# A change to a kernel

A Trainium2 kernel in raw Bass. Each change is traced through the code before it is run; then its result is given, and at the end why.

## The inputs

From the reference program:

~~~python
kernel_name = 'mk_decoder_preln_d1_seqx_r8_ea71b9'
~~~

The reference program's inputs, by name, type and shape:

~~~text
x: float32 [16, 128, 256]
fside_S2_0: float32 [128]
ctx_2048: float32 [16, 128, 256]
L0_attn_Wq: float32 [256, 256]
L0_attn_bq: float32 [256]
L0_attn_Wk: float32 [256, 256]
L0_attn_bk: float32 [256]
L0_attn_Wv: float32 [256, 256]
L0_attn_bv: float32 [256]
L0_attn_Wo: float32 [256, 256]
L0_attn_bo: float32 [256]
L0_xattn_k: float32 [16, 256]
L0_ffn_gate_w: float32 [16, 256]
L0_ffn_expert_gate_up: float32 [16, 352, 256]
L0_ffn_expert_down: float32 [16, 256, 176]
L0_ffn_shared_gate_up: float32 [1408, 256]
L0_ffn_shared_down: float32 [256, 704]
L0_ffn_shared_gate_vec: float32 [1, 256]
~~~

## The kernel

This version passes the check below. Parts that the changes do not touch are left out, as marked.

~~~python
from contextlib import ExitStack
import numpy as np
import concourse.bass as bass
from concourse import mybir
ALU = mybir.AluOpType
ACT = mybir.ActivationFunctionType
F32 = mybir.dt.float32
F16 = mybir.dt.float16
BF16 = mybir.dt.bfloat16
X = mybir.AxisListType.X
P = 128
E = 256
KC = E // P
HEADS, HD = 16, 16
GROUPS, SIDE = 16, 8
EXPERTS, TOP, INTER, SHARED = 16, 4, 176, 704
CHUNK = 512
# ... lines 18 to 21 left out
UNITS = KC + DT * E // UNIT
RING = 4
WS = 64.0
# ... lines 25 to 31 stand in the diff
def tiles(c):
    return [min(P, width(c) - t) for t in range(0, width(c), P)]
def segments(c):
    bounds = [(0, SHARED, EXPERTS)] + [(SHARED + e * INTER, SHARED + (e + 1) * INTER, e) for e in range(EXPERTS)]
    at, end = c * CHUNK, c * CHUNK + width(c)
# ... lines 37 to 39 left out
        self.b, self.half, self.par = b, half, par
def numbered(b):
    return Row(b, b // 2, b % 2)
class Signal:
    def __init__(self, sem, per):
        self.sem, self.per = sem, per
    def value(self, row, k=None, back=0):
        k = self.per if k is None else k
        return row.b * self.per + (k - back * self.per)
    def wait(self, eng, row, k=None, back=0):
        if isinstance(row.b, int) and row.b < back:
# ... lines 51 to 57 stand in the diff
        def sb(name, shape, dt=F32):
            return stack.enter_context(nc.sbuf_tensor(name, shape, dt))
        def sem(name):
            return stack.enter_context(nc.semaphore(name))
        def signal(name, per=1):
            return Signal(sem(name), per)
        wa = [sb(f"w_attn_{n}", [P, KC, AW], F16) for n in ("hi", "lo")]
# ... lines 65 to 84 stand in the diff
        var = [sb(f"ln_var{n}", [P, 1]) for n in range(3)]
        rstd = [sb(f"ln_rstd{n}", [P, 1]) for n in range(3)]
# ... lines 87 to 96 stand in the diff
        pT = [sb(f"probs_t_{n}", [P, 4, 4, P], F16) for n in ("hi", "lo")]
        mx = sb("row_neg_max", [P, 4, 4])
# ... lines 99 to 105 stand in the diff
        z = scratch[:, 2048:3072]
        sk1, sk2, o2, o2f = (scratch[:, n:n + E].rearrange("p (c n) -> p c n", c=KC)
                             for n in range(3072, 4096, E))
        kvh = [sb(f"kv_{n}", [P, KC, GROUPS, SIDE * SIDE], F16) for n in ("hi", "lo")]
        sks = sb("skip_sum", [P, KC, GROUPS])
        skc = sb("skip_out", [P, KC, P])
        places = stage[:].rearrange("p r n -> p (r n)")
        late = iter(np.cumsum([0, E, E, CHUNK, CHUNK, CHUNK, CHUNK]).tolist())
        def take(n, dt=F32):
            at = next(late)
# ... lines 116 to 135 left out
        def bank(name):
            return stack.enter_context(nc.psum_tensor(name, [P, 512], F32))
        pg, pu, ph, pacc = bank("ps_gate"), bank("ps_up"), bank("ps_inner_t"), bank("ps_out")
        pf = stack.enter_context(nc.psum_tensor("ps_front", [P, 4, 512], F32))
# ... lines 140 to 144 left out
        s_c = [sem(f"ctx_loaded{i}") for i in range(2)]
# ... lines 146 to 149 left out
        s_once = sem("constants_set")
# ... lines 151 to 155 left out
        xb_ready = signal("x_plus_bias_ready")
# ... lines 157 to 173 stand in the diff
        probs_T = signal("probs_transposed", 4)
# ... lines 175 to 178 left out
        o_ready = signal("attn_out_ready")
# ... lines 180 to 187 stand in the diff
        sk_mul = signal("skip_multiplied", 2)
# ... lines 189 to 191 left out
        gated = signal("conv_gated", 4)
        gsum = signal("conv_summed", 4)
        o2_ready = signal("conv_out_ready")
# ... lines 195 to 219 left out
        ring = lambda g: pf[:, g, :]
        def products(first, last):
            terms = ((0, 0), (0, 1), (1, 0))
            return [(a, b, first and n == 0, last and n == 2) for n, (a, b) in enumerate(terms)]
        ATT, MIX, MOE = 0, 1, 2
        def step(eng, att, mix, moe, prev, pieces, gate, turn, up, down, finish, fill=None):
            rows = (att, mix, moe)
# ... lines 227 to 248 left out
        def steps(eng, *fns, prepare=None):
# ... lines 250 to 265 left out
            turn, down, finish = fns[2], fns[4], fns[5]
# ... lines 267 to 273 stand in the diff
                return wgu[half][:, c, n].rearrange("p s n -> p (s n)")
            return wd[half][:, c].rearrange("p t n -> p (t n)")
        def wait_apart(eng, *waits):
            values = [v if isinstance(v, int) else eng.to_reg(v) for _, v in waits]
            eng.wait_ge(s_const, NCONST)
            for (semaphore, _), value in zip(waits, values):
                eng.wait_ge(semaphore, value)
# ... lines 281 to 283 left out
        def _(sp):
            def load_x(row):
                if not (isinstance(row.b, int) and row.b < 2):
                    wait_apart(sp, (normed[0].sem, normed[0].value(row, back=2)),
                               (xb_ready.sem, xb_ready.value(row, back=2)))
# ... lines 289 to 303 stand in the diff
            sp.dma_start(stage_a[:, AW:KC * AW], w_attn[:, AW:KC * AW]).then_inc(s_wa[1], 16)
# ... lines 305 to 307 left out
            for u in range(NC * UNITS):
                if u == RING:
                    sp.wait_ge(s_wa_lo, KC)
                    sp.dma_start(scratch[:], toep).then_inc(s_toep, 16)
# ... lines 312 to 335 left out
        def _(pe):
            def t_norm(pe, row):
                normed[0].wait(pe, row)
                lhs_lo.wait(pe, row, back=1)
                for c in range(KC):
                    last = nc.tensor.transpose(ring(3)[:, c * P:(c + 1) * P], xn[0][:, c * P:(c + 1) * P], id_sb[:])
                last.then_inc(xn_T.sem, 1)
            def project_qk(pe, row):
# ... lines 344 to 385 stand in the diff
                def piece(pe, row):
                    exped.wait(pe, row, g + 1)
                    if g < 2:
                        exped.wait(pe, row, g + 3)
                    else:
                        pT_lo.wait(pe, row, g - 1)
                    for s in range(4):
                        last = nc.tensor.transpose(ring(2 + g % 2)[:, s * P:(s + 1) * P], sm[:, g, s, :], id_sb[:])
                    last.then_inc(probs_T.sem, 1)
                return piece
            def attend(pe, row):
                pT_hi.wait(pe, row)
                pT_lo.wait(pe, row)
# ... lines 399 to 405 stand in the diff
                last.then_inc(av_ready.sem, 1)
# ... lines 407 to 411 left out
            def out_proj(pe, row):
                lhs_hi.wait(pe, row, 2)
                lhs_lo.wait(pe, row, 2)
                for kc in range(KC):
                    for a, b, first, end in products(kc == 0, kc == KC - 1):
# ... lines 417 to 438 stand in the diff
                            pe.wait_ge(s_t_lo, 1)
                    else:
                        gated.wait(pe, row, 2)
                    for h in range(8 * half, 8 * half + 8):
                        to = ring(h // 4 % 2)[:, (h % 4) * P:(h % 4) * P + P]
# ... lines 444 to 457 left out
            def t_norm3(pe, row):
# ... lines 459 to 462 left out
            def router(pe, row):
# ... lines 464 to 506 left out
            def down(pe, row, c):
# ... lines 508 to 511 left out
                for t, n in enumerate(tiles(c)):
                    for a, b, first, end in products(c == 0 and t == 0, c == NC - 1 and t == len(tiles(c)) - 1):
                        last = nc.tensor.matmul(pacc[:, 0:E], hT[a][0:n, t, :], wd[b][0:n, c, t, :],
                                                start=first, stop=end)
# ... lines 516 to 528 stand in the diff
            def lhs_split(n):
                def piece(act, row):
                    (xn_T, o_T)[n].wait(act, row)
                    if n == 0:
                        wo_ready.wait(act, row, back=1)
                    else:
                        v_ready.wait(act, row)
# ... lines 536 to 552 stand in the diff
                nc.scalar.activation(v_sb[0][:, :, 0:HD], v_f[:], ACT.Copy).then_inc(v_hi.sem, 1)
            def exp_probs(g):
                def piece(act, row):
                    maxed.wait(act, row, g + 1)
                    probs_T.wait(act, row, g + 1, back=1)
                    for s in range(4):
                        last = nc.scalar.activation(sm[:, g, s, :], ring(2 + g % 2)[:, s * P:(s + 1) * P],
                                                    ACT.Exp, bias=mx[:, g, s:s + 1])
                    last.then_inc(exped.sem, 1)
                return piece
            def copy_probs(g):
                def piece(act, row):
                    probs_T.wait(act, row, g + 1)
                    av_ready.wait(act, row, back=1)
                    nc.scalar.activation(pT[0][:, g, :, :].rearrange("p s n -> p (s n)"), ring(2 + g % 2),
                                         ACT.Copy).then_inc(pT_hi.sem, 1)
                return piece
            def split_kv(half):
                def piece(act, row):
                    kv_ready.wait(act, row, half + 1)
                    conv_ready.wait(act, row, half + 1, back=1)
                    groups = slice(8 * half, 8 * half + 8)
# ... lines 575 to 587 stand in the diff
                    up_ready.wait(act, row, back=2)
                nc.scalar.activation(xT[row.par][0][:].rearrange("p c n -> p (c n)"), ring(1)[:, 0:E],
                                     ACT.Copy).then_inc(xT_hi.sem, 1)
# ... lines 591 to 619 left out
            for kc in range(KC):
                act.wait_ge(s_wa[kc], 16)
                nc.scalar.activation(wa[0][:, kc, :], stage_a[:, kc * AW:(kc + 1) * AW], ACT.Copy,
                                     scale=WS).then_inc(s_wa_hi, 1)
            def split_toeplitz(act):
                act.wait_ge(s_toep, 16)
                nc.scalar.activation(toep_w[0][:].rearrange("p g c n -> p (g c n)"), scratch[:], ACT.Copy,
                                     scale=WS).then_inc(s_t_hi, 1)
            def prepare(act, u):
                if u == TOEP_AT:
                    split_toeplitz(act)
                c, n = divmod(u, UNITS)
                act.wait_ge(s_stage[u % RING], 16 * (u // RING + 1))
# ... lines 633 to 643 stand in the diff
        def _(dve):
            def norm(n, src_of, ready, used):
                def stats(dve, row):
                    ready(dve, row)
                    nc.vector.bn_stats(st6[n][:], src_of(row)).then_inc(ln_step[n].sem, 1)
                    wait_apart(dve, (ln_step[n].sem, ln_step[n].value(row, 1)))
                    nc.vector.bn_aggr(mv[n][:], st6[n][:]).then_inc(ln_step[n].sem, 1)
                    ln_step[n].wait(dve, row, 2)
                    nc.vector.tensor_scalar(var[n][:], mv[n][:, 1:2], EPS, None, ALU.add)\
                        .then_inc(ln_step[n].sem, 1)
                def result(dve, row):
                    rstd_ready[n].wait(dve, row)
                    used.wait(dve, row, back=1)
                    nc.vector.tensor_scalar(xn[n][:], src_of(row), mv[n][:, 0:1], rstd[n][:],
                                            ALU.subtract, ALU.mult).then_inc(normed[n].sem, 1)
# ... lines 659 to 665 stand in the diff
                    lhs_hi.wait(dve, row, n + 1)
                    nc.vector.tensor_tensor(tT[1][:].rearrange("p c n -> p (c n)"), ring(3)[:, 0:E],
                                            tT[0][:].rearrange("p c n -> p (c n)"), ALU.subtract)\
                        .then_inc(lhs_lo.sem, 1)
                return piece
# ... lines 671 to 677 stand in the diff
                v_hi.wait(dve, row)
                nc.vector.tensor_tensor(v_sb[1][:, :, 0:HD], v_f[:], v_sb[0][:, :, 0:HD], ALU.subtract)\
                    .then_inc(v_lo.sem, 1)
            def split_probs(g):
                def piece(dve, row):
                    pT_hi.wait(dve, row, g + 1)
                    nc.vector.tensor_tensor(pT[1][:, g, :, :].rearrange("p s n -> p (s n)"), ring(2 + g % 2),
# ... lines 685 to 707 stand in the diff
                    nc.vector.tensor_reduce(mx[:, g, :], ring(2 + g % 2).rearrange("p (s n) -> p s n", n=P), X,
                                            ALU.max, negate=True).then_inc(maxed.sem, 1)
                return piece
# ... lines 711 to 726 left out
            def skip_sum(dve, row):
# ... lines 728 to 732 left out
            def gate_conv(half, c):
                def piece(dve, row):
                    k = 2 * half + c
                    conv_ready.wait(dve, row, half + 1)
                    if k > 0:
                        gsum.wait(dve, row, k)
                    else:
                        gsum.wait(dve, row, back=1)
                        o2_ready.wait(dve, row, back=1)
# ... lines 742 to 748 stand in the diff
                    gated.wait(dve, row, k + 1)
                    nc.vector.tensor_reduce(o2[:, c, half * 64:half * 64 + 64],
                                            z[:, k % 2 * 512:k % 2 * 512 + 512].rearrange("p (n i) -> p n i", i=SIDE),
                                            X, ALU.add).then_inc(gsum.sem, 1)
                return piece
            def residual2(dve, row):
                o2_T.wait(dve, row)
                if not (isinstance(row.b, int) and row.b < 2):
                    dve.wait_ge(s_y[row.par], row.half * 16)
                nc.vector.scalar_tensor_tensor(out=x2[row.par][:], in0=ring(0)[:, 0:E], scalar=1.0 / WS, in1=x1[:],
                                               op0=ALU.mult, op1=ALU.add).then_inc(x2_ready.sem, 1)
            def moe_x_lo(dve, row):
# ... lines 761 to 807 left out
            def up(dve, row, c):
# ... lines 809 to 817 left out
                for lo, hi, e in segments(c):
                    last = nc.vector.scalar_tensor_tensor(
# ... lines 820 to 822 left out
            def finish(dve, row):
                down_done.wait(dve, row)
                nc.vector.scalar_tensor_tensor(out=x2[row.par][:], in0=pacc[:, 0:E], scalar=1.0 / WS,
                                               in1=x2[row.par][:], op0=ALU.mult, op1=ALU.add)\
# ... lines 827 to 837 stand in the diff
                dve.wait_ge(s_wa_hi, kc + 1)
                nc.vector.scalar_tensor_tensor(out=wa[1][:, kc, :], in0=stage_a[:, kc * AW:(kc + 1) * AW],
                                               scalar=WS, in1=wa[0][:, kc, :], op0=ALU.mult,
                                               op1=ALU.subtract).then_inc(s_wa_lo, 1)
            def split_toeplitz(dve):
                dve.wait_ge(s_t_hi, 1)
                nc.vector.scalar_tensor_tensor(out=toep_w[1][:].rearrange("p g c n -> p (g c n)"), in0=scratch[:],
                                               scalar=WS, in1=toep_w[0][:].rearrange("p g c n -> p (g c n)"),
                                               op0=ALU.mult, op1=ALU.subtract).then_inc(s_t_lo, 1)
            def prepare(dve, u):
# ... lines 848 to 851 left out
                nc.vector.scalar_tensor_tensor(out=unit_of(1, c, n), in0=stage[:, u % RING], scalar=WS,
                                               in1=unit_of(0, c, n), op0=ALU.mult, op1=ALU.subtract)\
                    .then_inc(s_w_lo, 1)
# ... lines 855 to 869 stand in the diff
        def _(pool):
            def add_bias(pool, row):
# ... lines 872 to 899 stand in the diff
                def piece(pool, row):
                    kv_hi.wait(pool, row, half + 1)
                    groups = slice(8 * half, 8 * half + 8)
                    nc.gpsimd.tensor_tensor(kvh[1][:, :, groups, :], kv[:, :, groups, :], kvh[0][:, :, groups, :],
                                            ALU.subtract).then_inc(kv_lo.sem, 1)
# ... lines 905 to 911 stand in the diff
                                        ALU.mult).then_inc(sk_mul.sem, 1)
            def skip_out(pool, row):
# ... lines 914 to 920 stand in the diff
                gsum.wait(pool, row)
                sk_out.wait(pool, row)
                o2_T.wait(pool, row, back=1)
                nc.gpsimd.tensor_tensor(o2f[:], o2[:], skc[:], ALU.add).then_inc(o2_ready.sem, 1)
            def root(n):
                def piece(pool, row):
                    ln_step[n].wait(pool, row)
                    nc.gpsimd.tensor_tensor(rstd[n][:], var[n][:], minus_half[:], ALU.pow)\
                        .then_inc(rstd_ready[n].sem, 1)
# ... lines 930 to 941 stand in the diff
    exps = -np.arange(0, HD, 2, dtype=np.float32) / np.float32(HD)
# ... lines 943 to 951 stand in the diff
    return {
# ... lines 953 to 966 stand in the diff
    ups = np.concatenate([sgu[SHARED:], egu[:, INTER:].reshape(-1, E)])
    downs = np.concatenate([sd.T, ed.transpose(0, 2, 1).reshape(-1, E)])
# ... lines 969 to 973 left out
    return np.concatenate([gu, dn], axis=1).reshape(NCHUNK * UNITS, P, UNIT)
def toeplitz(k):
# ... lines 976 to 996 stand in the diff
    nc = bacc.Bacc("TRN2", target_bir_lowering=False, num_devices=1)
# ... lines 998 to 1005 left out
~~~

## The check

Each version is built for the chip and then run in the instruction-level simulator with its race detector on. The run must end, and the outputs must be finite and agree with the reference within bounds. A version can fail by a data race, a semaphore race, a deadlock, NaN or inf, wrong values, a read of memory that it has not written, or a refusal by the build. The simulator fills memory that was never written with NaN and refuses most reads of bytes that still belong to an earlier tile. The race detector takes semaphore waits and drains, with what follows from them, as order. Queue order serves between TensorE's matmuls and transposes, except in the row-tile case below; on another engine it does not order a compute instruction's write after an earlier compute instruction's read, whatever the distance. It also counts as data races, when nothing orders them, two engines on one PSUM bank and 32-partition quadrant, reads included; two matmuls from different row tiles of one tiling mode into one bank and quadrant; and two Pool instructions in which different Q7 cores both read or both write the same 16 partitions, the cores being counted from each operand's start partition. A wait on an engine's compute instruction covers its earlier compute instructions. Most reads of SBUF or PSUM bytes last written under another tensor's name are refused, padding included.

## Change 1, to the kernel above

~~~diff
--- before.py
+++ after.py
@@ -25,7 +25,8 @@
 SILU = 0.5 / (WS * WS)
 EPS = 1e-5
 NEG = -1e30
-QK, V0, O0, R0, NR = 8 * P, 8 * P, 8 * P + E, 8 * P + 2 * E, EXPERTS + 1
+V0, O0, R0, NR = 2 * E, 3 * E, 4 * E, EXPERTS + 1
+ROWS = 64
 AW = R0 + 20
 def width(c):
     return min(CHUNK, INNER - c * CHUNK)
@@ -51,7 +52,7 @@
             return
         eng.wait_ge(self.sem, self.value(row, k, back))
 def build(nc, x, ctx_in, w_attn, w_moe, toep, bias_qk, bias_v, bias_o, skip,
-          trig, causal, ident, halves, out):
+          trig, causal, ident, out):
     NB = x.shape[0]
     stack = ExitStack()
     with stack:
@@ -65,20 +66,20 @@
         wgu = [sb(f"w_gate_up_{n}", [P, NCHUNK, KC, 2, CHUNK], F16) for n in ("hi", "lo")]
         wd = [sb(f"w_down_{n}", [P, NCHUNK, DT, E], F16) for n in ("hi", "lo")]
         toep_w = [sb(f"toeplitz_{n}", [P, GROUPS, 2, P], F16) for n in ("hi", "lo")]
-        bqk_sb = sb("bias_qk_sb", [P, 8])
+        bqk_sb = sb("bias_qk_sb", [P, 2 * E])
         bv_sb = sb("bias_v_sb", [P, E])
         bo_sb = sb("bias_o_sb", [P, E])
         skip_sb = sb("skip_sb", [P, P])
         skip64 = sb("skip_scaled_once", [P, P])
-        trig_sb = sb("trig_sb", [P, 2, 2, P])
+        trig_sb = sb("trig_sb", [P, 2, 2, HD])
         causal_sb = sb("causal_sb", [P, P])
         causal_b = sb("causal_bf16", [P, P], BF16)
         id_b = sb("identity_bf16", [P, P], BF16)
         id_sb = sb("identity", [P, P])
-        halves_sb = sb("halves_sb", [P, 2])
+        id_h = sb("identity_fp16", [P, P], F16)
         stage = sb("stage_moe", [P, RING, UNIT])
         x_sb = [sb(f"x_sb{i}", [P, E]) for i in range(2)]
-        c_sb = [sb(f"ctx_sb{i}", [P, E]) for i in range(2)]
+        c_sb = [sb(f"ctx_t_sb{i}", [P, KC, P]) for i in range(2)]
         xb = sb("x_plus_bias", [P, E])
         st6 = [sb(f"ln_stats{n}", [P, 6]) for n in range(3)]
         mv = [sb(f"ln_mean_var{n}", [P, 2]) for n in range(3)]
@@ -87,10 +88,11 @@
         xn = [sb(f"x_norm{n}", [P, E]) for n in range(3)]
         minus_half = sb("minus_half", [P, 1])
         tT = [sb(f"lhs_t_{n}", [P, KC, P], F16) for n in ("hi", "lo")]
-        qkb = sb("qk_biased", [P, 8, P])
-        qk = sb("qk_cos_then_roped", [P, 2, 2, P])
-        rs = sb("rope_sin", [P, 2, 2, P])
-        kmask = sb("k_by_parity", [P, 2, KC, P])
+        qkb = sb("qk_biased", [P, 2, HEADS, HD])
+        qk = sb("qk_cos_then_roped", [P, 2, HEADS, HD])
+        rs = sb("rope_sin", [P, 2, HEADS, HD])
+        terms = [sb(f"{n}_terms", [P, HEADS, ROWS], F16) for n in "qk"]
+        termT = [sb(f"{n}_terms_t", [P, HEADS // 2, P], F16) for n in "qk"]
         v_f = sb("v_biased", [P, HEADS, HD])
         v_sb = [sb(f"v_{n}", [P, HEADS, HD + 1], F16) for n in ("hi", "lo")]
         sm = sb("probs", [P, 4, 4, P])
@@ -99,7 +101,7 @@
         rsum = sb("softmax_recip", [P, HEADS])
         o_sb = sb("attn_out", [P, E])
         x1 = sb("x1", [P, E])
-        vcT = sb("v_ctx_t", [P, 2, KC, P])
+        vT = sb("v_t", [P, KC, P])
         scratch = sb("scratch", [P, 2 * GROUPS * P])
         stage_a = scratch[:, 0:KC * AW]
         kv = scratch[:, 0:2048].rearrange("p (c h n) -> p c h n", c=KC, h=GROUPS)
@@ -157,17 +159,20 @@
         xn_T = signal("xn_transposed")
         lhs_hi = signal("lhs_hi", 2)
         lhs_lo = signal("lhs_lo", 2)
-        q_ready = signal("q_projected")
-        k_ready = signal("k_projected")
+        qk_ready = signal("qk_projected")
         v_ready = signal("v_projected")
-        qk_biased = signal("qk_biased", 2)
+        qk_biased = signal("qk_biased")
         v_done = signal("v_done")
         v_hi = signal("v_hi")
         v_lo = signal("v_lo")
-        cos_done = signal("cos_done", 2)
-        sin_done = signal("sin_done", 2)
-        roped = signal("roped", 2)
-        k_masked = signal("k_masked")
+        cos_done = signal("cos_done")
+        sin_done = signal("sin_done")
+        roped = signal("roped")
+        term_hi = signal("qk_term_hi", 2)
+        term_lo = signal("qk_term_lo", 2)
+        terms_T = signal("qk_transposed", 2)
+        qT_ready = signal("q_t_ready")
+        kT_ready = signal("k_t_ready")
         scored = signal("scored", 2)
         maxed = signal("maxed", 4)
         exped = signal("exped", 4)
@@ -180,8 +185,8 @@
         o_T = signal("attn_out_transposed")
         wo_ready = signal("wo_ready")
         x1_ready = signal("x1_ready")
-        vc_T = signal("v_ctx_transposed")
-        vc_ready = signal("v_ctx_ready")
+        v_T = signal("v_transposed")
+        vT_ready = signal("v_t_ready")
         kv_ready = signal("kv_ready", 2)
         kv_hi = signal("kv_hi", 2)
         kv_lo = signal("kv_lo", 2)
@@ -267,7 +272,7 @@
             turn(eng, numbered(NB - 1), NC - 1)
             down(eng, numbered(NB - 1), NC - 1)
             finish(eng, numbered(NB - 1))
-        NCONST = 16 * 8
+        NCONST = 16 * 7
         TOEP_AT = 5
         def unit_of(half, c, n):
             if n < KC:
@@ -289,15 +294,14 @@
                 sp.dma_start(x_sb[row.par][:], x[row.b]).then_inc(s_x[row.par], 16)
             def load_ctx(row):
                 if not (isinstance(row.b, int) and row.b < 2):
-                    wait_apart(sp, (vc_T.sem, vc_T.value(row, back=2)))
+                    wait_apart(sp, (o2_ready.sem, o2_ready.value(row, back=2)))
                 sp.dma_start(c_sb[row.par][:], ctx_in[row.b]).then_inc(s_c[row.par], 16)
             def store_row(row):
                 wait_apart(sp, (y_ready.sem, y_ready.value(row)))
                 sp.dma_start(out[row.b], x2[row.par][:]).then_inc(s_y[row.par], 16)
-            for dst, src in ((id_sb, ident), (bqk_sb, bias_qk), (trig_sb, trig), (causal_sb, causal),
-                             (halves_sb, halves)):
+            for dst, src in ((id_sb, ident), (trig_sb, trig), (causal_sb, causal)):
                 sp.dma_start(dst[:], src).then_inc(s_const, 16)
-            for dst, src in ((bv_sb, bias_v), (bo_sb, bias_o), (skip_sb, skip)):
+            for dst, src in ((bqk_sb, bias_qk), (bv_sb, bias_v), (bo_sb, bias_o), (skip_sb, skip)):
                 sp.dma_start(dst[:], src.partition_broadcast(P)).then_inc(s_const, 16)
             sp.dma_start(stage_a[:, 0:AW], w_attn[:, 0:AW]).then_inc(s_wa[0], 16)
             load_x(numbered(0))
@@ -344,42 +348,48 @@
                 lhs_hi.wait(pe, row, 1)
                 lhs_lo.wait(pe, row, 1)
                 x1_ready.wait(pe, row, back=1)
-                for side, ready in ((0, q_ready), (1, k_ready)):
-                    for t in range(4):
-                        col = (4 * side + t) * P
-                        for kc in range(KC):
-                            for a, b, first, end in products(kc == 0, kc == KC - 1):
-                                last = nc.tensor.matmul(ring(2 + side)[:, t * P:(t + 1) * P],
-                                                        wa[a][:, kc, col:col + P], tT[b][:, kc, :],
-                                                        start=first, stop=end)
-                    last.then_inc(ready.sem, 1)
-            def project_v(pe, row):
-                qk_biased.wait(pe, row, 1)
                 for kc in range(KC):
                     for a, b, first, end in products(kc == 0, kc == KC - 1):
-                        last = nc.tensor.matmul(ring(2)[:, 0:E], tT[a][:, kc, :], wa[b][:, kc, V0:V0 + E],
+                        last = nc.tensor.matmul(ring(2), tT[a][:, kc, :], wa[b][:, kc, 0:2 * E],
+                                                start=first, stop=end)
+                last.then_inc(qk_ready.sem, 1)
+            def project_v(pe, row):
+                lhs_hi.wait(pe, row, 1)
+                lhs_lo.wait(pe, row, 1)
+                for kc in range(KC):
+                    for a, b, first, end in products(kc == 0, kc == KC - 1):
+                        last = nc.tensor.matmul(ring(3)[:, 0:E], tT[a][:, kc, :], wa[b][:, kc, V0:V0 + E],
                                                 start=first, stop=end)
                 last.then_inc(v_ready.sem, 1)
+            def t_terms(side):
+                def piece(pe, row):
+                    term_hi.wait(pe, row, side + 1)
+                    term_lo.wait(pe, row, side + 1)
+                    qk_biased.wait(pe, row)
+                    v_done.wait(pe, row)
+                    to = ring(2 + side).bitcast(F16)
+                    for j in range(HEADS // 2):
+                        two = terms[side][:, 2 * j:2 * j + 2, :].rearrange("p h r -> p (h r)")
+                        last = nc.tensor.transpose(to[:, j * P:(j + 1) * P], two, id_h[:])
+                    last.then_inc(terms_T.sem, 1)
+                return piece
             def scores(half):
                 def piece(pe, row):
                     if half == 0:
-                        roped.wait(pe, row)
-                        k_masked.wait(pe, row)
-                        qk_biased.wait(pe, row)
-                        v_done.wait(pe, row)
+                        qT_ready.wait(pe, row)
+                        kT_ready.wait(pe, row)
                     else:
                         exped.wait(pe, row, 2)
                     for bank in (2, 3):
-                        nc.tensor.matmul(ring(bank).rearrange("p (s n) -> p s n", n=P), id_b[:], causal_b[:].rearrange("p (a n) -> p a n", a=1).broadcast_to([P, 4, P]),
+                        nc.tensor.matmul(ring(bank).rearrange("p (s n) -> p s n", n=P), id_b[:],
+                                         causal_b[:].rearrange("p (a n) -> p a n", a=1).broadcast_to([P, 4, P]),
                                          start=True, stop=False, skip_group_check=True)
-                    for c in range(KC):
-                        for e in range(2):
-                            for g in range(2 * half, 2 * half + 2):
-                                rows = slice(32 * g, 32 * g + 32)
-                                s = 2 * c + e
-                                last = nc.tensor.matmul(ring(2 + g % 2)[:, s * P:(s + 1) * P], qk[rows, 0, c, :],
-                                                        kmask[rows, e, c, :], start=False, stop=True,
-                                                        skip_group_check=True)
+                    for n in range(8):
+                        h = 8 * half + n
+                        rows = slice(h % 2 * ROWS, h % 2 * ROWS + 3 * HD)
+                        last = nc.tensor.matmul(ring(2 + n // 4)[:, n % 4 * P:(n % 4 + 1) * P],
+                                                termT[0][rows, h // 2, :], termT[1][rows, h // 2, :],
+                                                start=False, stop=True, skip_group_check=True)
                     last.then_inc(scored.sem, 1)
                 return piece
             def t_probs(g):
@@ -399,7 +409,7 @@
                 v_hi.wait(pe, row)
                 v_lo.wait(pe, row)
                 for h in range(HEADS):
-                    g, s = (h % 8) // 2, 2 * (h // 8) + h % 2
+                    g, s = divmod(h, 4)
                     for a, b, first, end in products(True, True):
                         last = nc.tensor.matmul(ring(2)[:, h * 17:h * 17 + 17], pT[a][:, g, s, :],
                                                 v_sb[b][:, h, :], start=first, stop=end)
@@ -417,22 +427,19 @@
                         last = nc.tensor.matmul(ring(2)[:, 0:E], tT[a][:, kc, :], wa[b][:, kc, O0:O0 + E],
                                                 start=first, stop=end)
                 last.then_inc(wo_ready.sem, 1)
-            def t_vc(pe, row):
+            def t_v(pe, row):
                 normed[1].wait(pe, row)
-                pe.wait_ge(s_c[row.par], row.half * 16 + 16)
                 lg_ready.wait(pe, row, back=1)
                 gth_ready.wait(pe, row, back=1)
-                for n, src in ((0, xn[1]), (1, c_sb[row.par])):
-                    for c in range(KC):
-                        at = (2 * n + c) * P
-                        last = nc.tensor.transpose(ring(0)[:, at:at + P], src[:, c * P:(c + 1) * P], id_sb[:])
-                last.then_inc(vc_T.sem, 1)
+                for c in range(KC):
+                    last = nc.tensor.transpose(ring(0)[:, c * P:(c + 1) * P], xn[1][:, c * P:(c + 1) * P], id_sb[:])
+                last.then_inc(v_T.sem, 1)
             def conv(half):
                 def piece(pe, row):
                     kv_hi.wait(pe, row, half + 1)
                     kv_lo.wait(pe, row, half + 1)
                     if half == 0:
-                        vc_ready.wait(pe, row)
+                        vT_ready.wait(pe, row)
                         xT_lo.wait(pe, row, back=1)
                         if isinstance(row.b, int) and row.b == 0:
                             pe.wait_ge(s_t_hi, 1)
@@ -516,13 +523,13 @@
                 last.then_inc(down_done.sem, 1)
             pe.wait_ge(s_const, NCONST)
             pe.wait_ge(s_wa_lo, KC)
-            pe.wait_ge(s_once, 7)
+            pe.wait_ge(s_once, 10)
             pieces = {0.3: [(MIX, attend)], 0.6: [(MIX, t_attn)], 1.3: [(MIX, out_proj), (ATT, t_norm)],
-                      2.3: [(MIX, t_vc), (ATT, project_qk)], 2.6: [(ATT, project_v)],
-                      3.3: [(ATT, scores(0))], 3.6: [(MIX, conv(0))],
+                      2.3: [(MIX, t_v), (ATT, project_qk), (ATT, project_v)],
+                      3.3: [(ATT, t_terms(0)), (ATT, t_terms(1))], 3.6: [(ATT, scores(0)), (MIX, conv(0))],
                       4.3: [(ATT, scores(1))], 4.6: [(MIX, conv(1))],
                       5.3: [(ATT, t_probs(0)), (ATT, t_probs(1))], 5.6: [(MIX, t_conv)],
-                      6.3: [(ATT, t_probs(2)), (MIX, t_norm3), (ATT, t_probs(3))], 6.6: [(MIX, router)]}
+                      6.3: [(MIX, t_norm3), (ATT, t_probs(2)), (ATT, t_probs(3))], 6.6: [(MIX, router)]}
             steps(pe, pieces, gate, turn, up, down, none)
         @block.scalar
         def _(act):
@@ -536,17 +543,21 @@
                     nc.scalar.activation(tT[0][:].rearrange("p c n -> p (c n)"), ring(3)[:, 0:E],
                                          ACT.Copy).then_inc(lhs_hi.sem, 1)
                 return piece
-            def biased(side):
+            def split_terms(side):
                 def piece(act, row):
-                    (q_ready, k_ready)[side].wait(act, row)
-                    cos_done.wait(act, row, back=1)
-                    sin_done.wait(act, row, back=1)
-                    for t in range(4):
-                        n = 4 * side + t
-                        last = nc.scalar.activation(qkb[:, n, :], ring(2 + side)[:, t * P:(t + 1) * P],
-                                                    ACT.Identity, bias=bqk_sb[:, n:n + 1], scale=1.0 / WS)
-                    last.then_inc(qk_biased.sem, 1)
-                return piece
+                    roped.wait(act, row)
+                    terms_T.wait(act, row, side + 1, back=1)
+                    places = terms[side][:, :, 0:2 * HD if side == 0 else 3 * HD]
+                    places = places.rearrange("p h (t d) -> p h t d", d=HD)
+                    places = places if side == 0 else places[:, :, 0:3:2, :]
+                    nc.scalar.activation(places, qk[:, side].rearrange("p h (a d) -> p h a d", a=1)
+                                         .broadcast_to([P, HEADS, 2, HD]), ACT.Copy).then_inc(term_hi.sem, 1)
+                return piece
+            def copy_qT(act, row):
+                terms_T.wait(act, row, 1)
+                scored.wait(act, row, back=1)
+                nc.scalar.activation(termT[0][:].rearrange("p j n -> p (j n)"), ring(2).bitcast(F16), ACT.Copy)\
+                    .then_inc(qT_ready.sem, 1)
             def split_v(act, row):
                 v_done.wait(act, row)
                 av_ready.wait(act, row, back=1)
@@ -575,13 +586,12 @@
                     nc.scalar.activation(kvh[0][:, :, groups, :], kv[:, :, groups, :], ACT.Copy)\
                         .then_inc(kv_hi.sem, 1)
                 return piece
-            def copy_vc(act, row):
-                vc_T.wait(act, row)
-                gated.wait(act, row, back=1)
-                o2_ready.wait(act, row, back=1)
+            def copy_vT(act, row):
+                v_T.wait(act, row)
                 kv_ready.wait(act, row, back=1)
-                nc.scalar.activation(vcT[:].rearrange("p a c n -> p (a c n)"), ring(0),
-                                     ACT.Copy).then_inc(vc_ready.sem, 1)
+                sk_mul.wait(act, row, 1, back=1)
+                nc.scalar.activation(vT[:].rearrange("p c n -> p (c n)"), ring(0)[:, 0:E],
+                                     ACT.Copy).then_inc(vT_ready.sem, 1)
             def moe_x_hi(act, row):
                 xn3_T.wait(act, row)
                 if not (isinstance(row.b, int) and row.b < 2):
@@ -633,11 +643,12 @@
                 nc.scalar.activation(unit_of(0, c, n), stage[:, u % RING], ACT.Copy, scale=WS)\
                     .then_inc(s_w_hi, 1)
             pieces = {0: [(MOE, router_exp)], 0.6: [(MIX, lhs_split(1))], 1.3: [(ATT, lhs_split(0))],
-                      2.3: [(MIX, copy_vc), (ATT, biased(0)), (ATT, biased(1)), (MIX, split_kv(0))],
-                      3.3: [(ATT, split_v), (MIX, split_kv(1)), (ATT, exp_probs(0)), (ATT, exp_probs(1))],
+                      2.3: [(MIX, copy_vT)], 3: [(ATT, split_terms(0)), (ATT, split_terms(1)), (MIX, split_kv(0))],
+                      3.3: [(ATT, copy_qT), (ATT, split_v), (MIX, split_kv(1))],
+                      4: [(ATT, exp_probs(0)), (ATT, exp_probs(1))],
                       4.3: [(ATT, exp_probs(2)), (ATT, exp_probs(3))],
                       5.3: [(ATT, copy_probs(0)), (ATT, copy_probs(1))],
-                      6.3: [(ATT, copy_probs(2)), (MIX, moe_x_hi), (ATT, copy_probs(3))],
+                      6.3: [(MIX, moe_x_hi), (ATT, copy_probs(2)), (ATT, copy_probs(3))],
                       6.6: [(MIX, gate_tanh)]}
             steps(act, pieces, gate, turn, none, none, none, prepare=prepare)
         @block.vector
@@ -659,7 +670,7 @@
                 return stats, result
             norm1 = norm(0, lambda row: x_sb[row.par][:],
                          lambda dve, row: dve.wait_ge(s_x[row.par], row.half * 16 + 16), xn_T)
-            norm2 = norm(1, lambda row: x1[:], lambda dve, row: x1_ready.wait(dve, row), vc_T)
+            norm2 = norm(1, lambda row: x1[:], lambda dve, row: x1_ready.wait(dve, row), v_T)
             norm3 = norm(2, lambda row: x2[row.par][:], lambda dve, row: x2_ready.wait(dve, row), xn3_T)
             def lhs_split(n):
                 def piece(dve, row):
@@ -671,7 +682,7 @@
             def v_bias(dve, row):
                 v_ready.wait(dve, row)
                 nc.vector.scalar_tensor_tensor(
-                    out=v_f[:], in0=ring(2)[:, 0:E].rearrange("p (h d) -> p h d", d=HD), scalar=1.0 / WS,
+                    out=v_f[:], in0=ring(3)[:, 0:E].rearrange("p (h d) -> p h d", d=HD), scalar=1.0 / WS,
                     in1=bv_sb[:].rearrange("p (h d) -> p h d", d=HD), op0=ALU.mult, op1=ALU.add)\
                     .then_inc(v_done.sem, 1)
             def split_v(dve, row):
@@ -685,23 +696,33 @@
                                             pT[0][:, g, :, :].rearrange("p s n -> p (s n)"), ALU.subtract)\
                         .then_inc(pT_lo.sem, 1)
                 return piece
-            def rope(side):
+            def bias_qk(dve, row):
+                qk_ready.wait(dve, row)
+                sin_done.wait(dve, row, back=1)
+                nc.vector.scalar_tensor_tensor(out=qkb[:].rearrange("p s h d -> p (s h d)"), in0=ring(2),
+                                               scalar=1.0 / WS, in1=bqk_sb[:], op0=ALU.mult, op1=ALU.add)\
+                    .then_inc(qk_biased.sem, 1)
+            def rope_cos(dve, row):
+                qk_biased.wait(dve, row)
+                term_hi.wait(dve, row, back=1)
+                nc.vector.tensor_tensor(qk[:], qkb[:], trig_sb[:, :, 0:1, :].broadcast_to([P, 2, HEADS, HD]),
+                                        ALU.mult).then_inc(cos_done.sem, 1)
+            def rope_sum(dve, row):
+                cos_done.wait(dve, row)
+                sin_done.wait(dve, row)
+                nc.vector.tensor_tensor(qk[:], qk[:], rs[:], ALU.add).then_inc(roped.sem, 1)
+            def split_terms(side):
                 def piece(dve, row):
-                    qk_biased.wait(dve, row, side + 1)
-                    scored.wait(dve, row, back=1)
-                    cos = trig_sb[:, side, 0:1, :].broadcast_to([P, 2, P])
-                    nc.vector.tensor_tensor(qk[:, side], qkb[:, 4 * side:4 * side + 2, :], cos, ALU.mult)\
-                        .then_inc(cos_done.sem, 1)
-                    cos_done.wait(dve, row, side + 1)
-                    sin_done.wait(dve, row, side + 1)
-                    nc.vector.tensor_tensor(qk[:, side], qk[:, side], rs[:, side], ALU.add).then_inc(roped.sem, 1)
-                return piece
-            def mask_keys(dve, row):
-                roped.wait(dve, row)
+                    term_hi.wait(dve, row, side + 1)
+                    at = 2 * HD if side == 0 else HD
+                    nc.vector.tensor_tensor(terms[side][:, :, at:at + HD], qk[:, side], terms[side][:, :, 0:HD],
+                                            ALU.subtract).then_inc(term_lo.sem, 1)
+                return piece
+            def copy_kT(dve, row):
+                terms_T.wait(dve, row, 2)
                 scored.wait(dve, row, back=1)
-                for e in range(2):
-                    last = nc.vector.tensor_scalar(kmask[:, e], qk[:, 1], halves_sb[:, e:e + 1], None, ALU.mult)
-                last.then_inc(k_masked.sem, 1)
+                nc.vector.tensor_copy(termT[1][:].rearrange("p j n -> p (j n)"), ring(3).bitcast(F16))\
+                    .then_inc(kT_ready.sem, 1)
             def row_max(g):
                 def piece(dve, row):
                     scored.wait(dve, row, g // 2 + 1)
@@ -742,7 +763,7 @@
                     G2 = GROUPS // 2
                     y = pf[:, 0:2, :].rearrange("p b (h c n) -> p (b h) c n", h=4, c=2)[:, :, c, :]
                     y = y.rearrange("p h (j i) -> p h j i", i=SIDE)
-                    cT = vcT[:, 1, c, half * 64:half * 64 + 64].rearrange("p (h a i) -> p h a i", a=1, i=SIDE)
+                    cT = c_sb[row.par][:, c, half * 64:half * 64 + 64].rearrange("p (h a i) -> p h a i", a=1, i=SIDE)
                     zz = z[:, k % 2 * 512:k % 2 * 512 + 512].rearrange("p (h j i) -> p h j i", j=SIDE, i=SIDE)
                     nc.vector.tensor_tensor(zz, y, cT.broadcast_to([P, G2, SIDE, SIDE]), ALU.mult)\
                         .then_inc(gated.sem, 1)
@@ -827,11 +848,14 @@
                     .then_inc(y_ready.sem, 1)
             nc.vector.memset(v_sb[0][:, :, HD:HD + 1], 1.0).then_inc(s_once, 1)
             nc.vector.memset(v_sb[1][:, :, HD:HD + 1], 0.0).then_inc(s_once, 1)
+            for side in range(2):
+                nc.vector.memset(terms[side][:, :, 3 * HD:ROWS], 0.0).then_inc(s_once, 1)
             nc.vector.memset(lg[:, EXPERTS:], NEG).then_inc(s_once, 1)
             nc.vector.memset(picks[:, TOP:], NEG).then_inc(s_once, 1)
-            dve.wait_ge(s_once, 4)
+            dve.wait_ge(s_once, 6)
             dve.wait_ge(s_const, NCONST)
             nc.vector.tensor_copy(id_b[:], id_sb[:]).then_inc(s_once, 1)
+            nc.vector.tensor_copy(id_h[:], id_sb[:]).then_inc(s_once, 1)
             nc.vector.tensor_copy(causal_b[:], causal_sb[:]).then_inc(s_once, 1)
             nc.vector.tensor_scalar(skip64[:], skip_sb[:], WS, None, ALU.mult).then_inc(s_once, 1)
             for kc in range(KC):
@@ -855,15 +879,14 @@
             pieces = {0: [(ATT, norm1[0])],
                       0.3: [(ATT, norm1[1]), (MIX, normalise), (MOE, choose)], 0.6: [(MIX, lhs_split(1))],
                       1.3: [(ATT, lhs_split(0)), (MIX, residual1), (MIX, norm2[0])], 2: [(MIX, norm2[1])],
-                      2.3: [(ATT, rope(0)), (ATT, rope(1)), (ATT, mask_keys)],
-                      3: [(ATT, v_bias)],
-                      3.3: [(ATT, split_v), (ATT, row_max(0)), (ATT, row_max(1))],
-                      3.6: [(MIX, skip_sum), (MIX, gate_conv(0, 0))], 4: [(MIX, gate_conv(0, 1))],
-                      4.3: [(ATT, row_max(2)), (ATT, row_max(3))],
-                      4.6: [(MIX, gate_conv(1, 0))], 5: [(MIX, gate_conv(1, 1))],
+                      2.3: [(ATT, bias_qk), (ATT, rope_cos), (ATT, v_bias), (ATT, rope_sum)],
+                      3: [(ATT, split_terms(0)), (ATT, split_terms(1))],
+                      3.3: [(ATT, split_v), (ATT, copy_kT)], 3.6: [(ATT, row_max(0)), (ATT, row_max(1))],
+                      4: [(MIX, gate_conv(0, 0))], 4.3: [(MIX, gate_conv(0, 1)), (ATT, row_max(2)), (ATT, row_max(3))],
+                      4.6: [(MIX, skip_sum), (MIX, gate_conv(1, 0))], 5: [(MIX, gate_conv(1, 1))],
                       5.3: [(ATT, split_probs(0)), (ATT, split_probs(1))],
                       5.6: [(MIX, residual2), (MIX, norm3[0])], 6: [(MIX, norm3[1])],
-                      6.3: [(ATT, split_probs(2)), (MIX, moe_x_lo), (ATT, split_probs(3))],
+                      6.3: [(MIX, moe_x_lo), (ATT, split_probs(2)), (ATT, split_probs(3))],
                       6.6: [(MIX, logits), (MIX, top)]}
             steps(dve, pieces, gate, turn, up, none, finish, prepare=prepare)
         @block.gpsimd
@@ -872,28 +895,30 @@
                 pool.wait_ge(s_x[row.par], row.half * 16 + 16)
                 x1_ready.wait(pool, row, back=1)
                 nc.gpsimd.tensor_tensor(xb[:], x_sb[row.par][:], bo_sb[:], ALU.add).then_inc(xb_ready.sem, 1)
-            def rope_sin(side):
-                def piece(pool, row):
-                    qk_biased.wait(pool, row, side + 1)
-                    roped.wait(pool, row, side + 1, back=1)
-                    sin = trig_sb[:, side, 1:2, :].broadcast_to([P, 2, P])
-                    nc.gpsimd.tensor_tensor(rs[:, side], qkb[:, 4 * side + 2:4 * side + 4, :], sin, ALU.mult)\
-                        .then_inc(sin_done.sem, 1)
-                return piece
+            def rope_sin(pool, row):
+                qk_biased.wait(pool, row)
+                roped.wait(pool, row, back=1)
+                pairs = lambda t: t.rearrange("p s h (n two) -> p s h n two", two=2)
+                for odd in range(2):
+                    last = nc.gpsimd.tensor_tensor(
+                        pairs(rs[:])[:, :, :, :, odd], pairs(qkb[:])[:, :, :, :, 1 - odd],
+                        pairs(trig_sb[:, :, 1:2, :])[:, :, :, :, odd].broadcast_to([P, 2, HEADS, HD // 2]), ALU.mult)
+                last.then_inc(sin_done.sem, 1)
             def products_kv(half):
                 def piece(pool, row):
-                    vc_ready.wait(pool, row)
+                    vT_ready.wait(pool, row)
+                    pool.wait_ge(s_c[row.par], row.half * 16 + 16)
                     if isinstance(row.b, int) and row.b == 0:
                         pool.wait_ge(s_t_hi, 1)
                         pool.wait_ge(s_t_lo, 1)
                     G2 = GROUPS // 2
                     cols = slice(half * 64, half * 64 + 64)
                     for c in range(KC):
-                        vT = vcT[:, 0, c, cols].rearrange("p (h a i) -> p h a i", a=1, i=SIDE)
-                        cT = vcT[:, 1, c, cols].rearrange("p (h j a) -> p h j a", a=1, j=SIDE)
+                        vs = vT[:, c, cols].rearrange("p (h a i) -> p h a i", a=1, i=SIDE)
+                        cs = c_sb[row.par][:, c, cols].rearrange("p (h j a) -> p h j a", a=1, j=SIDE)
                         last = nc.gpsimd.tensor_tensor(
                             kv[:, c, half * G2:(half + 1) * G2, :].rearrange("p h (j i) -> p h j i", i=SIDE),
-                            cT.broadcast_to([P, G2, SIDE, SIDE]), vT.broadcast_to([P, G2, SIDE, SIDE]), ALU.mult)
+                            cs.broadcast_to([P, G2, SIDE, SIDE]), vs.broadcast_to([P, G2, SIDE, SIDE]), ALU.mult)
                     last.then_inc(kv_ready.sem, 1)
                 return piece
             def split_kv(half):
@@ -905,7 +930,7 @@
                 return piece
             def skip_products(pool, row):
                 sk_sum.wait(pool, row, back=1)
-                nc.gpsimd.tensor_tensor(sk1[:], vcT[:, 0], vcT[:, 1], ALU.mult).then_inc(sk_mul.sem, 1)
+                nc.gpsimd.tensor_tensor(sk1[:], vT[:], c_sb[row.par][:], ALU.mult).then_inc(sk_mul.sem, 1)
                 sk_mul.wait(pool, row, 1)
                 nc.gpsimd.tensor_tensor(sk2[:], sk1[:],
                                         skip64[:].rearrange("p (a n) -> p a n", a=1).broadcast_to([P, KC, P]),
@@ -914,7 +939,7 @@
                 sk_sum.wait(pool, row)
                 o2_ready.wait(pool, row, back=1)
                 nc.gpsimd.tensor_tensor(skc[:].rearrange("p c (g j) -> p (c g) j", j=SIDE),
-                                        vcT[:, 1].rearrange("p c (g j) -> p (c g) j", j=SIDE),
+                                        c_sb[row.par][:].rearrange("p c (g j) -> p (c g) j", j=SIDE),
                                         sks[:].rearrange("p c (g a) -> p (c g) a", a=1)
                                         .broadcast_to([P, KC * GROUPS, SIDE]), ALU.mult).then_inc(sk_out.sem, 1)
             def conv_out(pool, row):
@@ -930,12 +955,12 @@
                 return piece
             nc.gpsimd.memset(minus_half[:], -0.5).then_inc(s_half, 1)
             pool.wait_ge(s_half, 1)
-            pool.wait_ge(s_once, 7)
+            pool.wait_ge(s_once, 10)
             pool.wait_ge(s_const, NCONST)
             pieces = {0: [(ATT, root(0))], 1.3: [(MIX, root(1))],
-                      2.3: [(MIX, products_kv(0)), (ATT, rope_sin(0)), (ATT, rope_sin(1)), (MIX, products_kv(1)),
+                      2.3: [(MIX, products_kv(0)), (ATT, rope_sin), (MIX, products_kv(1)),
                             (MIX, split_kv(0)), (MIX, split_kv(1)), (MIX, skip_products)],
-                      4: [(MIX, skip_out)], 5: [(MIX, conv_out)], 5.6: [(MIX, root(2)), (ATT, add_bias)]}
+                      4.6: [(MIX, skip_out)], 5: [(MIX, conv_out)], 5.6: [(MIX, root(2)), (ATT, add_bias)]}
             steps(pool, pieces, none, none, none, none, none)
 def rope_tables():
     pos = np.arange(P, dtype=np.float32)[:, None]
@@ -943,9 +968,7 @@
     thetas = np.repeat(np.power(np.float32(10000.0), exps), 2)
     angles = (pos * thetas[None, :]).astype(np.float32)
     sign = np.where(np.arange(HD) % 2 == 0, -1.0, 1.0)
-    cos = np.cos(angles).T
-    sin = np.sin(angles).T * sign[:, None]
-    both = np.stack([np.tile(cos, (P // HD, 1)), np.tile(sin, (P // HD, 1))], axis=1).astype(np.float32)
+    both = np.stack([np.cos(angles), np.sin(angles) * sign], axis=1).astype(np.float32)
     return np.stack([both * np.float32(HD ** -0.5), both], axis=1)
 def constants():
     at = np.arange(P)
@@ -953,14 +976,12 @@
         "trig": rope_tables(),
         "causal": np.where(at[None, :] > at[:, None], NEG, 0.0).astype(np.float32),
         "ident": np.eye(P, dtype=np.float32),
-        "halves": np.stack([(at // HD) % 2 == 0, (at // HD) % 2 == 1], axis=1).astype(np.float32),
     }
 def by_rows(w):
     return w.reshape(KC, P, -1).transpose(1, 0, 2)
 def attention_weights(Wq, Wk, Wv, Wo, gate_w, gate_vec):
-    swap = np.arange(E) ^ 1
     pad = np.zeros((E, AW - R0 - NR), np.float32)
-    w = np.concatenate([Wq, Wq[:, swap], Wk, Wk[:, swap], Wv, Wo, gate_w.T, gate_vec.T, pad], axis=1)
+    w = np.concatenate([Wq, Wk, Wv, Wo, gate_w.T, gate_vec.T, pad], axis=1)
     return by_rows(w).reshape(P, KC * AW)
 def expert_weights(egu, ed, sgu, sd):
     gates = np.concatenate([sgu[:SHARED], egu[:, :INTER].reshape(-1, E)])
@@ -976,21 +997,19 @@
     padded = np.concatenate([np.zeros((GROUPS, P - 1), np.float32), k], axis=1)
     at = P - 1 + np.arange(2 * P)[None, :] - np.arange(P)[:, None]
     return padded[:, at].transpose(1, 0, 2).reshape(P, GROUPS, 2, P)
-def bias_columns(bq, bk):
-    swap = np.arange(E) ^ 1
-    return np.stack([b.reshape(KC, P)[c] for b in (bq, bq[swap], bk, bk[swap]) for c in range(KC)], axis=1)
 def kernel(**inputs):
     import concourse.bacc as bacc
     from concourse.bass_utils import run_bass_kernel_spmd
     a = {n: np.asarray(v) for n, v in inputs.items()}
     arrays = {
-        "x": a["x"], "ctx_in": a["ctx_2048"],
+        "x": a["x"],
+        "ctx_in": a["ctx_2048"].reshape(-1, P, KC, P).transpose(0, 3, 2, 1),
         "w_attn": attention_weights(a["L0_attn_Wq"], a["L0_attn_Wk"], a["L0_attn_Wv"], a["L0_attn_Wo"],
                                     a["L0_ffn_gate_w"], a["L0_ffn_shared_gate_vec"]),
         "w_moe": expert_weights(a["L0_ffn_expert_gate_up"], a["L0_ffn_expert_down"],
                                 a["L0_ffn_shared_gate_up"], a["L0_ffn_shared_down"]),
         "toep": toeplitz(a["L0_xattn_k"]),
-        "bias_qk": bias_columns(a["L0_attn_bq"], a["L0_attn_bk"]),
+        "bias_qk": np.concatenate([a["L0_attn_bq"], a["L0_attn_bk"]]),
         "bias_v": a["L0_attn_bv"], "bias_o": a["L0_attn_bo"], "skip": a["fside_S2_0"],
         **constants(),
     }
~~~

### Trace

1. Hunks in order.
   - Constants: V0=512, O0=768, R0=1024, ROWS=64.
   - SBUF: `bqk_sb` [P,512], `trig_sb` [P,2,2,16], `id_h` fp16, `c_sb` [P,KC,P], `qkb/qk/rs` [P,2,16,16], `terms` fp16 [P,16,64], `termT` fp16 [P,8,128], `vT`.
   - Signals: `qk_ready`, `term_hi/lo`, `terms_T`, `qT_ready`, `kT_ready`, `v_T`, `vT_ready`. NCONST becomes 112.
   - SP: context reload waits on `o2_ready`; bias broadcast.
   - PE: q/k to ring(2), v to ring(3), fp16 transposes into rings 2 and 3, K=48 score matmuls, `t_v`.
   - ACT: `split_terms`, `copy_qT`, `copy_vT`.
   - DVE: `bias_qk`, `rope_cos`, `rope_sum`, `split_terms`, `copy_kT`; `s_once` totals 10.
   - Pool: `rope_sin` in two instructions, conv operands from `c_sb`.
   - Host: tables, weights, transposed context.

2. Counts. Constants: 3 plain plus 4 broadcast is 7 DMAs, 112. `s_once`: memsets 2+2+2=6, then `id_b`, `id_h`, `causal_b`, `skip64` give 10. The `dve.wait_ge(s_once, 6)` matches the six memsets.

3. Name clash: `terms = [sb(...)]` in build, while `products` has a local `terms = ((0,0),...)`. That one is local to a function, so `terms[side]` in the pieces reaches the outer list. `places` in `split_terms` is assigned inside the piece and so is local; the outer `places` is untouched.

4. Term layout. Q: hi in 0:16 and 16:32, lo in 32:48. K: `places[:, :, 0:3:2, :]` puts hi in 0:16 and 32:48, lo at 16:32. Row products: qhi·khi, qhi·klo, qlo·khi, the wanted three. Columns 48:64 are memset zero, so each transpose reads written bytes. The slice 0:3:2 on length 3 selects 0 and 2. The ACT input is [P,16,1→2,16] broadcast from `qk[:, side]`: [P,16,16] rearranged, fine. Four dimensions including the partition: legal.

5. Transposes. `to` is ring(2+side) bitcast to fp16: [P,1024]; eight blocks of 128 columns fill the 2 KiB bank. Input and output are both fp16 and the identity is fp16. Writes are unit step, even length. The Trainium skill's PSUM page says a transpose writes the input dtype uncast, in pairs within one word, so aligned pairs land in place. `two` has 2*64=128 columns. Out partition for head h=2j+i is i*64+r; scores take `rows = h%2*64 .. +48` and `termT[..][rows, h//2]`, agreeing.

6. Do the fp16 transposes wait for bank owners? Ring 2 held q/k, read by `bias_qk` → `qk_biased`; ring 3 held v, read by `v_bias` → `v_done`. Both are waited. Next, ring 2 is read by ACT `copy_qT`, ring 3 by DVE `copy_kT`; scores wait `qT_ready` and `kT_ready`. Closed.

7. Score matmuls and row tiles. K=48 at row starts 0 and 64: alternating heads use different row groups (0-63 and 64-127 of the array). Heads 0 and 1 both write ring(2) (n//4=0), all 128 output partitions. Does anything order them? The loop runs `for n in range(8)`, with `rows` alternating each n and the bank `2 + n // 4`. So n=0 (rows 0..47) and n=1 (rows 64..111) write bank 2 back to back, with no wait between. The check counts "two matmuls from different row tiles of one tiling mode into one bank and quadrant" as a race, and queue order serves "except across row tiles". The PSUM page of the Trainium skill says different row tiles cannot access one bank at the same time and that software must synchronise.

8. Is a 48-row operand really a row tile? K=48 does not fit 32 rows; the next tile size is 64, and starts 0 and 64 are the two 64-row positions. The operands start on different partitions and cover disjoint row groups, and both are in one 64-row mode. The removed code looped g inside: consecutive matmuls on `rows = slice(32*g, 32*g+32)` went to `ring(2 + g % 2)`, so in a half, g=2*half and 2*half+1 are different row tiles in different banks: each bank had exactly one row tile per half. That is the pattern the change gives up: heads of one parity are spread over both banks now. The identity matmul before uses K=128, a different mode, so it is outside this clause.

9. Could the layout avoid it? Bank 2 receives n=0..3 with row starts 0,64,0,64; bank 3 likewise. Both row tiles hit all four quadrants of one bank, since the output is 128 partitions. No line separates them; `last.then_inc(scored.sem, 1)` follows only after all eight.

10. Remaining places. v path: `project_v` writes ring 3 after `lhs_lo`, which follows the DVE read of ring 3. `project_qk` waits `x1_ready` back=1, covering ring 2's old `wo` output.

11. `rope_cos` rewrites `qk` after `term_hi` back=1 (both ACT reads); the old DVE `split_terms` reads of `qk` are on the same engine. `sin_done` back=1 protects `qkb` from Pool. Is the DVE read of `qkb` by `rope_cos` ordered before the next `bias_qk`? `rope_sum` waits `cos_done` on DVE, so it is. The DVE `split_terms` read of `qk` in row b precedes `rope_cos` b+1: PE waits `term_lo`, then `terms_T`, and DVE's `copy_kT` waits `terms_T`. Ordered.

12. `terms` rewritten by ACT wait `terms_T` back=1. `termT` rewrites wait `scored` back=1, k=2. Pool `rope_sin`: two instructions write interleaved columns, each Q7 core keeping its own partitions. Five-dimensional views: [P,2,16,8] after indexing, four dims. `rs` is guarded by `roped` back=1.

13. Context: `c_sb` is reloaded after `o2_ready` of two rows earlier. Conv reads on DVE feed `gsum`, waited by `conv_out`; `skip_out` reads finish before `sk_out`, and `sk_mul` is chained. DVE `gate_conv` sees the load through `conv_ready` ← kv ← `s_c` wait on Pool. `skc`/`kv` guards are unchanged. `vT` rewrite waits `kv_ready` and `sk_mul` 1, its Pool readers.

14. Deadlock by piece order: PE 3.3 transposes wait `term_lo` from DVE 3, which waits ACT 3's `term_hi`, which waits `roped` at DVE 2.3, which waits Pool `rope_sin` behind `products_kv(0)`, needing `vT_ready` from ACT 2.3 ← `t_v` at PE 2.3. ACT's 2.3 precedes 3, so no cycle. DVE's `gate_conv` at 4 follows `conv(0)` at PE 3.6. `skip_sum` at 4.6 precedes Pool's `skip_out`. The chain runs.

15. Weighing: buffer rotation and counts hold. The one unordered pair is the score matmuls of adjacent heads, row tiles 0 and 64 into one bank and quadrant, on every row from the first `scores(0)`. Values would be right in form and the build has no visible objection. The forecast is a data race reported on PSUM bank 2 at the first pair of heads.

Verdict before the run: it fails with a data race (chance of passing: 6 in 100).

### Result

The version failed with a data race.

~~~text
PsumBankConflict: PSUM bank conflict (core 0): PE WRITE(ps_front) and the earlier PE WRITE(ps_front) both use PSUM bank 6, partitions 0-31, and nothing orders them: the earlier instruction is PE instruction #33 and engine PE is only synchronized with PE instructions through #30. PSUM collision: two Tensor Engine matmuls from different row tiles (stationary operands at SBUF partitions 0 and 64, tiling mode 64x128) write the same PSUM bank quadrant (partitions 0-127 and 0-127) without ordering. The PE array runs different row tiles of one tiling mode concurrently; on trn2 this is NRT error 1004 (PSUM_COLLISION) at 4 or more fp32 columns per matmul and silently wrong sums at 1-2 columns.
Prior Instruction I-266 :  PE Matmult out=[dt.float32@ps_front_set+1024:[[2048, 128], [1, 128]]] in=[dt.float16@k_terms_t_set:[[1024, 48], [1, 128]], dt.float16@q_terms_t_set:[[1024, 48], [1, 128]]] start_tensor_calc=False stop_tensor_calc=True tile_size=(64, 128) tile_position=(0, 0) 
Current Instruction I-267 :  PE Matmult out=[dt.float32@ps_front_set+1152:[[2048, 128], [1, 128]]] in=[dt.float16@k_terms_t_set+65536:[[1024, 48], [1, 128]], dt.float16@q_terms_t_set+65536:[[1024, 48], [1, 128]]] start_tensor_calc=False stop_tensor_calc=True tile_size=(64, 128) tile_position=(64, 0) 
~~~

## Trying a fix

Steps 7 and 9 found this: PE writes I-266 and I-267 are n=0 and n=1, row tiles 0 and 64 in mode 64x128, both in PSUM bank 6, which is `ring(2)`. A repair can give each bank one row tile, with `attend` indexing probabilities likewise.

~~~diff
--- before.py
+++ after.py
@@ -388,5 +388,5 @@
                         h = 8 * half + n
                         rows = slice(h % 2 * ROWS, h % 2 * ROWS + 3 * HD)
-                        last = nc.tensor.matmul(ring(2 + n // 4)[:, n % 4 * P:(n % 4 + 1) * P],
+                        last = nc.tensor.matmul(ring(2 + n % 2)[:, n // 2 * P:(n // 2 + 1) * P],
                                                 termT[0][rows, h // 2, :], termT[1][rows, h // 2, :],
                                                 start=False, stop=True, skip_group_check=True)
@@ -410,5 +410,5 @@
                 v_lo.wait(pe, row)
                 for h in range(HEADS):
-                    g, s = divmod(h, 4)
+                    g, s = 2 * (h // 8) + h % 2, h % 8 // 2
                     for a, b, first, end in products(True, True):
                         last = nc.tensor.matmul(ring(2)[:, h * 17:h * 17 + 17], pT[a][:, g, s, :],
~~~

Even heads now stay on row tile 0 and bank `ring(2)`, odd heads on row tile 64 and `ring(3)`, in both halves, so no bank receives two row tiles. The maxima, exponentials and transposes treat each g and s alike; `attend` maps every head back to its slot. No wait, count or buffer size changes. The remaining risk is a later fault that this early stop hid, or a left-out line that assumes the head order. Chance of passing: 87 in 100.

The patched version passed the check.

The pass confirms that one row tile per bank closes the conflict and that `attend` reads the new places; the two hunks were tested only together, and nothing was run on a chip. The patch cures the fault and adds no wait. It gives up the plain head order of `divmod(h, 4)`. A PE wait between heads of different parity would keep that order, at the price of a semaphore.

## Why change 1 failed

The deciding rule is in the check: queue order does not serve between TensorE matmuls from different row tiles of one tiling mode into one bank and quadrant. The Trainium skill's PSUM page gives the hardware side: such tiles may not access one bank at the same time, and software must synchronise them.

Before the change, `ring(2 + g % 2)` gave each bank one row tile per half, and `exped.wait(pe, row, 2)` separated the halves.

The fault is a real one on trn2: that page reports error 1004 measured for such matmuls at 4 or more fp32 columns, and these have 128.

The trace in hindsight. The forecast was right in the kind of failure and in the pair. Step 15 says "PSUM bank 2", which is the index in `ring(2)`; the message counts the same bank as 6. Step 7 decided the case, with the tiling mode of step 8 and the shared quadrants of step 9.

To carry over. When a change packs short-K matmuls at different start partitions, list the row tile against the PSUM bank and quadrants for each matmul; different row tiles of one tiling mode in one bank and quadrant need a real wait or an explicit drain between them, separate banks or separate quadrants. If the placement moves, check that the later reader's index follows it.
